# A change to a kernel

A Trainium2 kernel in raw Bass. Each change is traced through the code before it is run; then its result is given, and at the end why.

## The inputs

From the reference program:

~~~python
kernel_name = 'mk_gnn_resnorm_d2_gnn_r8_2a0757'
~~~

The reference program's inputs, by name, type and shape:

~~~text
x: float32 [12500, 128]
src: int32 [200000]
dst: int32 [200000]
edge_attr_128: float32 [200000, 128]
L0_gnn_W_l: float32 [128, 128]
L0_gnn_W_r: float32 [128, 128]
L0_gnn_att: float32 [4, 32]
L0_gnn_bias: float32 [128]
L0_gnn_ln_gamma: float32 [128]
L0_gnn_ln_beta: float32 [128]
L1_gnn_W1: float32 [128, 128]
L1_gnn_b1: float32 [128]
L1_gnn_W2: float32 [128, 128]
L1_gnn_b2: float32 [128]
~~~

## The kernel

This version passes the check below. Parts that the changes do not touch are left out, as marked.

~~~python
from contextlib import ExitStack
import concourse.bass as bass
from concourse import mybir
F32 = mybir.dt.float32
I32 = mybir.dt.int32
ALU = mybir.AluOpType
ACT = mybir.ActivationFunctionType
AX = mybir.AxisListType
P = 128
D = 128
H = 4
C = D // H
T = 8
G = P * T
U = 4
UP = 10
R = 5
HC = C + 1
WC = H * HC + H
NA = 48
# ... lines 21 to 25 left out
EXTRA = 0
LAST = 2
REAL = 12500
# ... lines 29 to 35 stand in the diff
    def __add__(self, n):
        return Group(self.j, self.c + n, self.u)
    def times(self, a, b=0):
        return a * self.c + b if self.j is None else self.j * (self.u * a) + (a * self.c + b)
    def use(self, a, b, ring=U):
        at = a * (self.c // ring) + b
        return at if self.j is None else self.j * (a * (self.u // ring)) + at
    def at_least(self, n):
        return self.j is not None or self.c >= n
def node_loop(eng, pairs, stages):
    def steps(j, numbers):
        for c in numbers:
            for stage, lag in stages:
                if j is not None or 0 <= c - lag < pairs:
                    stage(Group(j, c - lag, UP))
    steps(None, range(UP))
    with eng.Fori(0, pairs // UP - 1) as j:
        steps(j, range(UP, 2 * UP))
    steps(None, range(pairs, pairs + max(lag for _, lag in stages)))
def sweep(eng, groups, step, ends=None, layer=0, back=1):
# ... lines 56 to 67 left out
def walk(eng, tag, groups, step, back, extra=0, wants=()):
# ... lines 69 to 95 left out
def wait_alone(eng, waits, sem, value):
    eng.wait_ge(sem, value)
    eng.sem_inc(waits, 1)
class Chain:
    def __init__(self, eng, sem):
        self.eng, self.sem, self.base, self.n = eng, sem, 0, 0
    def at(self, base, n=0):
        self.base, self.n = base, n
    def mark(self, ins):
        self.n += 1
        ins.then_inc(self.sem, 1)
    def link(self, ins):
        self.mark(ins)
        self.eng.wait_ge(self.sem, self.base + self.n)
def build(nc, a, out, edges, groups, blocks):
    nodes, real = blocks * P, REAL
    pairs = blocks // 2
# ... lines 113 to 120 left out
    with ctx:
# ... lines 122 to 126 left out
        xr_table = nc.dram_tensor("xr_table", (nodes + P, D), F32, kind="Internal").ap()
        sums_table = nc.dram_tensor("sums_table", (nodes + P, WC), F32, kind="Internal").ap()
        e_table = nc.dram_tensor("e_table", (nodes, H), F32, kind="Internal").ap()
# ... lines 130 to 135 left out
        node_id = sb("node_id", [P, blocks])
# ... lines 137 to 139 left out
        att_col = sb("att_col", [P, 1])
        att_heads = sb("att_heads", [P, NA])
# ... lines 142 to 148 left out
        ends_i = sb("ends_i", [1, 2 * groups], I32)
        firsts = sb("firsts", [P, groups])
        first_f = sb("first_f", [1, groups])
        ones = sb("ones", [1, P])
        spans = sb("spans", [1, 2 * groups], I32)
        starts = sb("starts", [1, groups + EXTRA + 2], I32)
        spots = groups // U + LAST
        homes = sb("homes", [1, spots + 2], I32)
        xr = sb("xr", [P, blocks + 1, D])
        sums = sb("sums", [P, blocks, WC])
        e_self = sb("e_self", [P, blocks, H])
        src_idx = [sb(f"src_idx{s}", [P, T], I32) for s in range(U)]
        dst_near = [sb(f"dst_near{s}", [P, T + 2], I32) for s in range(U)]
        dst_row = [sb(f"dst_row{s}", [P, G + T], I32) for s in range(U)]
# ... lines 163 to 167 left out
        prod = sb("prod", [P, T, D])
        wmsg = [sb(f"wmsg{s}", [P, T, WC]) for s in range(2)]
        win = sb("win", [P, WC])
        dst_big, dst_rel = [sb(f"dst_big{s}", [P, T + 2]) for s in range(2)], sb("dst_rel", [P, T])
# ... lines 172 to 178 left out
        r_exp, first_node = sb("r_exp", [P, H]), sb("first_node", [P, U])
# ... lines 180 to 198 left out
        firsts_bank = pA[0][:, 0:groups]
# ... lines 200 to 202 left out
        def S(name):
            if name not in sems:
                sems[name] = nc.alloc_semaphore(name)
            return sems[name]
        def end_phase(*kept):
            ending = [n for n in sems if n not in kept]
            nc.clear_and_free_semaphores([sems[n] for n in ending])
            nc.all_engine_barrier()
            for n in ending:
                del sems[n]
# ... lines 213 to 216 left out
        xr_rows = xr_table[0:nodes, :].rearrange("(q p b) d -> p q (b d)", b=2, p=P)
# ... lines 218 to 227 left out
        ring_c = (slots(node_of[0]) + slots(node_of[1]))[0:R]
        ring_d = (slots(dst_row[0]) + slots(dst_row[1]))[0:R]
        ring_e = (slots(dst_row[2]) + slots(dst_row[3]))[0:R]
        def split(t):
            return t[:, :, :].rearrange("p (q b) k -> p q b k", b=2)
        xr_pair, e_self_pair, sums_pair = split(xr[:, 0:blocks, :]), split(e_self), split(sums)
        xr_of = xr[:, 0:blocks, :].rearrange("p (q b) d -> p q (b d)", b=2)
        def heads_of(t):
            return t.rearrange("p b (h c) -> p b h c", h=H)
        def two(t):
            return t[:, :].unsqueeze(1).to_broadcast([P, 2, D])
        with nc.Block() as block:
            @block.sync
            def _(sp):
                for t, n in ((w_lr[:, 0:D], "W_l"), (w_lr[:, DW:DW + D], "W_r")):
                    sp.dma_start(t, a[n]).then_inc(S("products_in"), 16)
                def load(q):
                    if q.at_least(2 * R):
                        sp.wait_ge(S("x_taken"), q.times(1, 1 - 2 * R))
                    s = q.c % (2 * R)
# ... lines 248 to 262 stand in the diff
                pool.memset(ident[:, :], 0.0).then_inc(S("ident0"), 1)
                pool.wait_ge(S("ident0"), 1)
                pool.affine_select(out=ident[:, :], in_=ident[:, :], compare_op=ALU.not_equal, fill=1.0,
                                   base=0, pattern=[[-1, P]], channel_multiplier=1).then_inc(S("ident_ready"), 1)
# ... lines 267 to 272 stand in the diff
                    pool.tensor_tensor(e_of, e_of, ring_w[q.c % R][:, :, D:DW], ALU.add).then_inc(S("e_made"), 1)
                node_loop(pool, pairs, [(add_linear, 0)])
            @block.tensor
            def _(pe):
                pe.wait_ge(S("ident_ready"), 1)
                def across(q):
                    pe.wait_ge(S(f"x_in{q.c % (2 * R)}"), q.use(16, 16, 2 * R))
                    if q.at_least(2):
                        pe.wait_ge(S("xT_ready"), q.times(1, -1))
                    for b in range(2):
                        ins = pe.transpose((pT1, pT2)[q.c % 2][:, b * P:(b + 1) * P], ring_x[q.c % (2 * R)][:, b, :],
                                           ident[:, :])
                    ins.then_inc(S("x_taken"), 1)
                def product(q):
                    pe.wait_ge(S("xT_ready"), q.times(1, 1))
                    if not q.at_least(1):
                        pe.wait_ge(S("products_in"), 32)
                        pe.wait_ge(S("linear_ready"), 1)
                    if q.at_least(2):
                        pe.wait_ge(S("xr_ready"), q.times(1, -1))
                        pe.wait_ge(S("self_added"), q.times(1, -1))
                    for b in range(2):
# ... lines 295 to 303 stand in the diff
                act.dma_start(att_col[:, :], a["att"].rearrange("(p o) -> p o", o=1)).then_inc(S("att_in"), 16)
                act.preload_act_table_set("natural_log_exp_and_others")
                act.wait_ge(S("eps_made"), 1)
                act.activation(warm[:, :], eps[:, :], ACT.Copy).then_inc(S("act_ready"), 1)
                ends = a["dst"][1:1 + groups * G].rearrange("(o g e) -> o g e", o=1, e=G)
                end_of = ends_i[:, :].rearrange("o (g k) -> o g k", k=2)
# ... lines 310 to 317 stand in the diff
                    n = min(P, nodes - first)
                    act.dma_start(x1_table[first:first + n, :], win[0:n, 0:D]).then_inc(S("pad_out"), 16)
                def copy_xT(q):
                    act.wait_ge(S("x_taken"), q.times(1, 1))
                    pT = (pT1, pT2)[q.c % 2]
                    act.activation(ring_a[q.c % R], pT[:, 0:2 * P].rearrange("p (b n) -> p b n", b=2), ACT.Copy)\
                       .then_inc(S("xT_ready"), 1)
                def copy_out(q):
                    s = q.c % R
                    act.wait_ge(S("lr_ready"), q.times(1, 1))
                    if q.at_least(R):
                        act.wait_ge(S(f"xl_out{s}"), q.use(16, 0, R))
                        act.wait_ge(S("e_made"), q.times(1, 1 - R))
# ... lines 331 to 333 left out
                node_loop(act, pairs, [(copy_xT, 0), (copy_out, 1)])
                act.wait_ge(S("act_ready"), 1)
                act.wait_ge(S("pad_out"), 16 + 16 * -(-(nodes - real) // P))
            @block.vector
            def _(v):
                done = 0
                def link(ins):
                    nonlocal done
                    done += 1
                    ins.then_inc(S("node_chain"), 1)
                    v.wait_ge(S("node_chain"), done)
                v.memset(eps[:, :], EPS).then_inc(S("eps_made"), 1)
                v.memset(win[:, :], 0.0).then_inc(S("zeros_ready"), 1)
                v.wait_ge(S("att_in"), 32)
                v.wait_ge(S("products_in"), 32)
                att_part = relu_h[0][:, 0, :]
                link(v.tensor_tensor(att_part, w_lr[:, 0:D], att[:, :], ALU.mult))
                link(v.tensor_reduce(w_lr[:, D:DW], att_part.rearrange("p (h c) -> p h c", h=H), AX.X, ALU.add))
                link(v.tensor_scalar(w_lr[:, D:DW], w_lr[:, D:DW], GAT_SLOPE, None, ALU.mult))
                v.sem_inc(S("linear_ready"), 1)
                link(v.tensor_scalar(att[:, :], att[:, :], 1.0 - GAT_SLOPE, None, ALU.mult))
# ... lines 355 to 360 left out
                v.memset(carry_b[:, :], -BIG)
                v.wait_ge(S("iota_ready"), 2)
# ... lines 363 to 402 stand in the diff
                    v.wait_ge(S("xr_ready"), n)
                    r = lr_bank[q.c % 2][:, :, DW:DW + D]
                    v.tensor_tensor(h_self, ring_w[q.c % R][:, :, 0:D], r, ALU.add).then_inc(S("self_added"), 1)
                    v.wait_ge(S("self_added"), n)
                    v.scalar_tensor_tensor(h_self, h_self, 0.0, two(att), ALU.max, ALU.mult).then_inc(S("self_weighed"), 1)
                def sum_self(q):
                    v.wait_ge(S("self_weighed"), q.times(1, 1))
# ... lines 410 to 419 stand in the diff
            if "xl" in tables:
                for s in range(R):
                    eng.wait_ge(S(f"xl_out{s}"), 16 * (pairs // R))
# ... lines 423 to 431 left out
        def sums_of(k0, k1):
            return msets[:, k0:k1, at_sums:at_sums + 2 * WC].rearrange("p f (b k) -> p f b k", b=2)
# ... lines 434 to 473 left out
        def load_sums(act, start, k, landed):
            act.dma_start(piece(k, at_sums, 2 * WC), at_rows(sums_table, act, start, WC)).then_inc(S(landed), 16)
# ... lines 476 to 522 left out
        def variances(v, k0, k1, tag, n):
# ... lines 524 to 531 left out
            v.tensor_scalar(st[:, :, :, 8], st[:, :, :, 7], EPS, None, ALU.add).then_inc(S(f"{tag}_var_eps"), 1)
# ... lines 533 to 535 left out
        def refine(v, k0, k1, tag, n):
# ... lines 537 to 539 left out
            v.tensor_tensor(square, guess, guess, ALU.mult).then_inc(S(f"{tag}_square"), 1)
            v.wait_ge(S(f"{tag}_square"), n)
            v.scalar_tensor_tensor(square, square, -0.5, st[:, :, :, 8], ALU.mult, ALU.mult).then_inc(S(f"{tag}_error"), 1)
            v.wait_ge(S(f"{tag}_error"), n)
            v.scalar_tensor_tensor(guess, square, 1.5, guess, ALU.add, ALU.mult).then_inc(S(f"{tag}_root"), 1)
# ... lines 545 to 551 left out
            sp.dma_start(dst_near[s][:, 0:n + 2], bass.AP(a["dst"].tensor, g.times(G), [[n, P], [1, n + 2]]))\
              .then_inc(S(f"near_in0{s}"), 16)
            sp.dma_start(dst_row[s][:, 0:n * P + 2], bass.AP(a["dst"].tensor, g.times(G), [[0, P], [1, n * P + 2]]))\
              .then_inc(S(f"row_in0{s}"), 16)
        def load_sources(sp, g):
            s, n = g.c % U, tiles(g)
            sp.wait_ge(S("src_taken0"), g.times(1, 2))
            sp.dma_start(src_idx[s][:, 0:n], bass.AP(a["src"].tensor, g.times(G), [[n, P], [1, n]]))\
              .then_inc(S(f"src_in0{s}"), 16)
        with nc.Block() as block:
            @block.sync
            def _(sp):
                base, n, n_more, home = (sp.alloc_register(r) for r in ("sp_base", "sp_n", "sp_n_more", "sp_home"))
                sp.reg_mov(n_more, 0)
                def window(first):
                    rows_at = sp.snap(first, min_val=0, max_val=nodes - 1)
                    return bass.AP(xr_table.tensor, rows_at * D, [[D, P], [1, D]])
                def step(g, near):
                    if g.j is None and g.c >= groups:
                        return
                    if merge_phase(g) == 3:
                        m = merge_of(g)
                        sp.load([home], homes[0:1, bass.ds(m.times(1), 1)])
                        wait_alone(sp, sp_waits, S("e_out"), 16)
                        wait_alone(sp, sp_waits, S("m_residual"), m.times(1, 1))
                        load_rows(sp, home, 0, "m_rows_in")
                    s = g.c % U
# ... lines 579 to 584 stand in the diff
                    def further():
                        sp.reg_add(base, base, P)
                        sp.reg_add(n_more, n_more, 1)
# ... lines 588 to 595 stand in the diff
                for k in range(LAST):
                    load_rows(sp, last_homes[k], 1 + k, "last_rows_in")
                for s in range(BACK):
                    sp.wait_ge(S(f"rows_free0{s}"), groups // U + 1)
                    sp.dma_start(src_idx[s][:, :], bass.AP(a["src"].tensor, s * G, [[T, P], [1, T]]))\
                      .then_inc(S(f"src_in1{s}"), 16)
            @block.gpsimd
            def _(pool):
                tables_stored(pool, ("xl",))
                def gather(s, n):
                    for t in range(n):
                        pool.indirect_dma_start(rows[s][:, t, 0:DW], None, xl_table[:, :],
                                                bass.IndirectOffsetOnAxis(ap=src_idx[s][:, t:t + 1], axis=0))\
                            .then_inc(S(f"gathered0{s}"), 16)
                with pool.Fori(0, groups // U - 1) as j:
                    for s in range(U):
                        wait_alone(pool, pool_waits, S(f"src_in0{s}"), j * 16 + 16)
                        wait_alone(pool, pool_waits, S(f"rows_free0{s}"), j + 1)
                        gather(s, T)
                for s in range(U):
                    wait_alone(pool, pool_waits, S(f"src_in0{s}"), 16 * (groups // U))
# ... lines 617 to 619 left out
            def _(pe):
# ... lines 621 to 625 left out
                pe.sem_inc(S("xr_more_used"), 1)
                pe.sem_inc(S("node_more_used"), 1)
                pe.sem_inc(S("edge_more_used"), 1)
                pe.sem_inc(S("m_residual"), 1)
# ... lines 630 to 637 left out
                def targets(g, span):
# ... lines 639 to 643 left out
                    def further():
# ... lines 645 to 650 left out
                        pe.sem_inc(S("node_more_used"), 1)
# ... lines 652 to 669 left out
                def sum_up(g, span):
# ... lines 671 to 677 left out
                    def further():
# ... lines 679 to 682 left out
                        pe.sem_inc(S("summed"), 1)
# ... lines 684 to 704 left out
                def step(g, near):
# ... lines 706 to 728 left out
                    if g.at_least(1):
# ... lines 730 to 732 left out
                    if not g.at_least(1):
                        turn_pens(g + 1).then_inc(S("first_turned"), 1)
                    if g.at_least(1):
# ... lines 736 to 738 left out
                sweep(pe, groups, step, spans)
            @block.scalar
            def _(act):
                n, n_win, n_out, node = (act.alloc_register(r) for r in ("act_n", "act_n_win", "act_n_out", "act_node"))
                act.reg_mov(n_win, 0)
                act.reg_mov(n_out, 0)
# ... lines 745 to 758 stand in the diff
                def next_home(m):
                    act.load([home], homes[0:1, bass.ds(m.times(1, 1), 1)])
                def merge_exp(m, k0, k1):
# ... lines 762 to 766 left out
                def merge_out(m, k, start):
                    act.wait_ge(S("m_b_offset"), m.times(1, 1))
                    act.wait_ge(S("x1_out"), m.times(16, 16))
# ... lines 770 to 778 stand in the diff
                        act.wait_ge(S("h_ready"), g.times(2, half + 1))
                        act.activation(relu_h[0][:, k:to, :], ph[0][:, k:to, :], ACT.Relu, scale=1.0 - GAT_SLOPE)\
                           .then_inc(S("relu_ready"), 1)
# ... lines 782 to 784 left out
                def keep(g, span, between):
                    def visit(k):
# ... lines 787 to 789 left out
                        act.wait_ge(S("win_out"), count(n_out))
                        act.activation(win[:, :], pA[k][:, 0:WC], ACT.Copy).then_inc(S("win_ready"), 1)
                        if k == 0 and not (g.j is None and g.c + 2 >= groups):
# ... lines 793 to 796 left out
                        at = act.snap(node, min_val=0, max_val=nodes - 1)
                        act.dma_start(bass.AP(sums_table.tensor, at * WC, [[WC, P], [1, WC]]), win[:, :])\
                           .then_inc(S("win_out"), 16)
# ... lines 800 to 812 left out
                def enlarge(g):
                    act.wait_ge(S(f"near_in0{g.c % U}"), g.use(16, 16))
                    n = tiles(g) + 2
                    act.activation(dst_big[g.c % 2][:, 0:n], dst_near[g.c % U][:, 0:n], ACT.Copy, scale=BIG).then_inc(S("big_made"), 1)
# ... lines 817 to 829 left out
                def step(g, near):
# ... lines 831 to 843 left out
                    if not (g.j is None and g.c + 1 >= groups):
# ... lines 845 to 847 left out
                    def exp_now():
                        if not (g.j is None and g.c >= groups):
# ... lines 850 to 856 left out
                    if g.at_least(1):
                        keep(g + -1, near(g + -1), exp_now)
                    else:
# ... lines 860 to 865 stand in the diff
                    if merge_phase(g) == 4:
                        merge_out(merge_of(g), 0, home)
                        next_home(merge_of(g))
                sweep(act, groups, step, spans)
                last_homes = act_last[:] = [act.alloc_register(f"act_home{k}") for k in range(LAST)]
                act.load(last_homes, homes[0:1, spots - LAST:spots])
                act.reg_add(n_out, n_out, 16)
                wait_alone(act, act_waits, S("win_out"), count(n_out))
# ... lines 874 to 876 left out
            def _(v):
# ... lines 878 to 882 left out
                for s in range(U):
                    v.sem_inc(S(f"rows_free0{s}"), 1)
                v.sem_inc(S("dst_taken0"), U)
                v.sem_inc(S("src_taken0"), U)
# ... lines 887 to 896 stand in the diff
                    first, to = first_node[:, s:s + 1], tiles(g) * P
                    ids = dst_row[s][:, 1:1 + to].rearrange("n (p t) -> n p t", t=tiles(g))
                    def further():
# ... lines 900 to 902 left out
                        v.tensor_scalar(first, first, float(P), None, ALU.add).then_inc(S("more_chain"), 1)
                        v.wait_ge(S("more_chain"), count(n_hide))
                        v.tensor_scalar(in_tiles(node_more, tiles(g)), ids, first, None, ALU.is_equal).then_inc(S("node_more_made"), 1)
# ... lines 906 to 908 left out
                    v.tensor_tensor(last_node[:, s:s + 1], first, dst_row[s][:, to:to + 1], ALU.is_equal)
                def pens_of(g):
                    return step_pen if tiles(g) == T else last_step_pen
                def prepare(g):
                    big, n = dst_big[g.c % 2], tiles(g)
                    v.wait_ge(S("big_made"), g.times(1, 1))
                    v.tensor_tensor(by_head(pens_of(g), n)[:, :, 1:n], big[:, 1:n].unsqueeze(1).to_broadcast([P, H, n - 1]),
                                    big[:, 2:n + 1].unsqueeze(1).to_broadcast([P, H, n - 1]), ALU.subtract)\
# ... lines 917 to 921 left out
                def maxima(g):
# ... lines 923 to 926 left out
                    v.tensor_tensor(by_head(logit, n), by_head(products, n), linear, ALU.add).then_inc(S("logits_made"), 1)
# ... lines 928 to 930 left out
                    v.tensor_tensor_scan(run[:, 0:H * n][:, ::-1], pens[:, :0:-1], fwd[:, 0:H * n][:, ::-1], -BIG,
                                         ALU.add, ALU.max).then_inc(S("run_ready"), 1)
                def weigh(g):
# ... lines 934 to 936 left out
                    v.tensor_tensor(heads[:, :, :, 0:C], rows[s][:, 0:n, 0:D].rearrange("p t (h c) -> p t h c", h=H),
                                    weights[:, :, 0:n].rearrange("p h t -> p t h").unsqueeze(3).to_broadcast([P, n, H, C]), ALU.mult)\
                     .then_inc(S(f"rows_free0{s}"), 1)
                def carry(g):
                    if g.at_least(1):
# ... lines 942 to 944 left out
                        v.tensor_tensor(by(carried), by(pick), r_exp[0:1, :].unsqueeze(2).to_broadcast([1, H, HC]),
                                        ALU.mult).then_inc(S("carried_made"), 1)
                        v.wait_ge(S("carried_made"), g.times(1, 1))
                        v.tensor_tensor(first_message, first_message, carried[:, 0:H * HC], ALU.add)
                def across(g):
# ... lines 950 to 952 left out
                    v.tensor_tensor_scan(carry_f[:, 1:P + 1], row_pen[:, 0, :], pT1[0:H, 0:P], carry_f[:, 0:1],
                                         ALU.add, ALU.max)
                    v.tensor_tensor_scan(carry_b[:, P - 1::-1], row_pen[:, 1, ::-1], pT1[0:H, 2 * P - 1:P - 1:-1],
# ... lines 956 to 962 stand in the diff
                                                        near_row.unsqueeze(1).to_broadcast([P, n_of, P]), ALU.is_equal)
                    def further():
# ... lines 965 to 968 left out
                        v.tensor_scalar(dst_rel[:, 0:n_of], dst_rel[:, 0:n_of], -float(P), None, ALU.add)\
# ... lines 970 to 973 left out
                def shift(g):
# ... lines 975 to 978 left out
                    v.tensor_tensor(from_fn, back[:, 0:H].unsqueeze(2).to_broadcast([P, H, n]),
                                    pen_first[g.c % 2][:, 0:n].unsqueeze(1).to_broadcast([P, H, n]), ALU.add)
                    soft.link(v.tensor_tensor(from_bn, back[:, H:2 * H].unsqueeze(2).to_broadcast([P, H, n]),
                                              pen_last[g.c % 2][:, 0:n].unsqueeze(1).to_broadcast([P, H, n]), ALU.add))
# ... lines 983 to 1015 left out
                def clear_neighbours(m):
                    n = (blocks + 1) * P - m.c * clear if m.j is None else clear
                    v.tensor_copy(neigh_t[:, bass.ds(m.times(clear), min(n, clear))], zero[:, :].to_broadcast([P, min(n, clear)]))
                def step(g, near):
                    last = g + -1
                    more = not (g.j is None and g.c >= groups)
# ... lines 1022 to 1028 stand in the diff
                    if not (g.j is None and g.c + 1 >= groups):
                        further_one_hots(g + 1, near(g + 1))
                    if g.at_least(1):
# ... lines 1032 to 1034 left out
                    if not (g.j is None and g.c + 2 >= groups):
                        first_of(g + 2)
                    if g.at_least(1):
                        edge_one_hot(last, near(last))
                    if not (g.j is None and g.c + 1 >= groups):
# ... lines 1040 to 1075 left out
        with nc.Block() as block:
# ... lines 1077 to 1085 left out
            def _(act):
# ... lines 1087 to 1092 left out
                for f in range(LAST):
                    wait_alone(act, act_waits, S("last_made"), 1 + f)
                    wait_alone(act, act_waits, S("x1_out"), 16 * (spots - LAST + 1 + f))
                    act.dma_start(at_rows(x1_table, act, act_last[f], D), piece(1 + f, at_out)).then_inc(S("x1_out"), 16)
                wait_alone(act, act_waits, S("x1_out"), 16 * spots + 16)
                n64 = act.alloc_register("act_n64")
                act.reg_mov(n64, 64)
                def rest_scales(start, n, n16):
# ... lines 1101 to 1104 left out
                    act.sem_inc(S("rest_ready"), 1)
# ... lines 1106 to 1118 left out
            def _(v):
# ... lines 1120 to 1154 left out
                def rest_steps(start, n, n16):
                    links = [0]
                    def link(ins):
                        links[0] += 1
                        ins.then_inc(S(f"rest_link{links[0]}"), 1)
                        wait_alone(v, v_waits, S(f"rest_link{links[0]}"), n())
                    wait_alone(v, v_waits, S("rest_ready"), n())
                    link(weights_in(v, 0, 1, link))
                    v.sem_inc(S("rest_exp_in"), 1)
# ... lines 1164 to 1196 left out
        with nc.Block() as block:
            @block.sync
            def _(sp):
                sp.dma_start(dst_all[:, 0:groups - 1, :], bass.AP(a["dst"].tensor, 1, [[T, P], [G, groups - 1], [1, T]]))\
                  .then_inc(S("dsts_in"), 16)
                sp.dma_start(dst_all[:, groups - 1, 0:tiles_of_last],
                             bass.AP(a["dst"].tensor, 1 + (groups - 1) * G, [[tiles_of_last, P], [1, tiles_of_last]]))\
# ... lines 1204 to 1207 left out
                def load(g):
                    s, n = g.c % U, tiles(g)
                    sp.wait_ge(S("neigh_summed"), g.times(1, 1))
                    if g.at_least(BACK):
                        sp.dma_start(src_idx[s][:, 0:n], bass.AP(a["src"].tensor, g.times(G), [[n, P], [1, n]]))\
                          .then_inc(S(f"src_in1{s}"), 16)
                    for p, parts, w in [(0, P, T)] if n == T else shares_of_last:
                        src = bass.AP(a["edge_attr"].tensor, g.times(G * D, p * n * D), [[n * D, parts], [1, w * D]])
                        sp.dma_start(attr[s][p:p + parts, 0:w, :].rearrange("p t d -> p (t d)"), src).then_inc(S(f"attr_in{s}"), 16)
# ... lines 1217 to 1244 left out
            def _(pe):
                n, n_sum = pe.alloc_register("pe1_n"), pe.alloc_register("pe1_n_sum")
                pe.reg_mov(n_sum, 0)
                pe.sem_inc(S("neigh_summed"), U)
# ... lines 1249 to 1254 left out
                pe.sem_inc(S("x1_used"), U)
                pe.sem_inc(S("z_made"), 2)
# ... lines 1257 to 1301 left out
            def _(act):
                act.sem_inc(S("normed"), 1)
                act.sem_inc(S("rows_out"), 32)
# ... lines 1305 to 1335 left out
                act.sem_inc(S("left_done"), 1)
                def finish_left(start, n, n16):
# ... lines 1338 to 1347 left out
                    act.sem_inc(S("left_done"), 1)
                left_over(act, "act1l", finish_left, left, P)
            @block.vector
            def _(v):
# ... lines 1352 to 1354 left out
                v.sem_inc(S("added"), U)
                v.sem_inc(S("hT_made"), 1)
                v.sem_inc(S("act_made"), 1)
# ... lines 1358 to 1361 left out
                v.tensor_tensor(rel_all[:, groups - 1, 0:tiles_of_last], dst_all[:, groups - 1, 0:tiles_of_last],
                                firsts[:, groups - 1:groups].to_broadcast([P, tiles_of_last]), ALU.subtract).then_inc(S("rel_made"), 1)
# ... lines 1364 to 1374 left out
                def mark_further(g, span):
                    def further():
                        v.reg_add(n_sum, n_sum, 1)
                        v.reg_add(at, at, P)
                        v.tensor_scalar(rel_more[:, 0:tiles(g)], rel_more[:, 0:tiles(g)], -float(P), None, ALU.add).then_inc(S("rel_more"), 1)
# ... lines 1380 to 1382 left out
                        v.tensor_tensor(nodes_from(at), nodes_from(at), more_bank, ALU.add).then_inc(S("more_added"), 1)
# ... lines 1384 to 1388 left out
                def add(g, span):
# ... lines 1390 to 1393 left out
                def hidden(of, start, ready):
                    v.scalar_tensor_tensor(of, across_bank, 2.0, nodes_from(start), ALU.mult, ALU.add).then_inc(S(ready), 1)
                def leaky_of(of, ready):
                    v.scalar_tensor_tensor(of, of, MLP_SLOPE, z_bank, ALU.mult, ALU.max).then_inc(S(ready), 1)
# ... lines 1398 to 1448 left out
def kernel(**inputs):
# ... lines 1450 to 1453 left out
    src, dst = np.asarray(inputs["src"]), np.asarray(inputs["dst"])
    n, edges = x.shape[0], src.shape[0]
    blocks = -(-(n + 1) // (2 * UP * P)) * 2 * UP
    groups = -(-edges // (U * G)) * U
# ... lines 1458 to 1477 left out
~~~

## The check

Each version is built for the chip and then run in the instruction-level simulator with its race detector on. The run must end, and the outputs must be finite and agree with the reference within bounds. A version can fail by a data race, a semaphore race, a deadlock, NaN or inf, wrong values, a read of memory that it has not written, or a refusal by the build. The simulator fills memory that was never written with NaN and refuses most reads of bytes that still belong to an earlier tile.

## Change 1, to the kernel above

~~~diff
--- before.py
+++ after.py
@@ -29,7 +29,7 @@
 SPAN = 2 * P
 LAG = 1
 BACK = 3
-AHEAD = 1
+AHEAD = 2
 class Group:
     def __init__(self, j, c, u=U):
         self.j, self.c, self.u = j, c, u
@@ -248,15 +248,15 @@
                     sp.dma_start(ring_x[s], x_pair[q.times(1)]).then_inc(S(f"x_in{s}"), 16)
                 def store(q):
                     s = q.c % R
+                    if q.j is None and q.c < AHEAD:
+                        sp.dma_start(src_idx[q.c][:, :], bass.AP(a["src"].tensor, q.c * G, [[T, P], [1, T]]))\
+                          .then_inc(S(f"src_in0{q.c}"), 16)
                     sp.wait_ge(S("xl_ready"), q.times(1, 1))
                     sp.dma_start(xl_pair[q.times(1)], ring_w[s]).then_inc(S(f"xl_out{s}"), 16)
-                    if s == R - 1:
+                    if s == R - 1 and q.c % UP < R:
                         sp.wait_ge(S("xr_ready"), q.times(1, 1))
                         sp.dma_start(xr_rows[:, bass.ds(q.times(1, 1 - R), R), :], xr_of[:, bass.ds(q.times(1, 1 - R), R), :])\
                           .then_inc(S("xr_out"), 16)
-                for g in range(AHEAD):
-                    sp.dma_start(src_idx[g][:, :], bass.AP(a["src"].tensor, g * G, [[T, P], [1, T]]))\
-                      .then_inc(S(f"src_in0{g}"), 16)
                 node_loop(sp, pairs, [(load, 0), (store, 7)])
             @block.gpsimd
             def _(pool):
@@ -267,6 +267,26 @@
                 pool.iota(iota_i[:, :], pattern=[[1, P]], base=0, channel_multiplier=0).then_inc(S("iota_ready"), 1)
                 pool.iota(ids_i[:, :], pattern=[[P, blocks]], base=0, channel_multiplier=1)\
                     .then_inc(S("iota_ready"), 1)
+                link = Chain(pool, S("const_chain")).link
+                pool.wait_ge(S("ends_in"), 32)
+                ends_f, behind = (prod[:, :, :].rearrange("p t d -> p (t d)")[0:1, k:k + n] for k, n in ((0, 2 * groups), (512, groups - 1)))
+                firsts_f, lasts_f = (ends_f.rearrange("o (g k) -> o g k", k=2)[:, :, k] for k in range(2))
+                pool.memset(ones[:, :], 1.0)
+                link(pool.tensor_copy(ends_f, ends_i[:, :]))
+                pool.memset(ends_f[:, 0:1], 0.0)
+                pool.memset(ends_f[:, 2 * groups - 1:2 * groups], float(real - 1))
+                link(pool.tensor_scalar(behind, lasts_f[:, 0:groups - 1], 1.0, None, ALU.add))
+                link(pool.tensor_tensor(firsts_f[:, 1:groups], firsts_f[:, 1:groups], behind, ALU.subtract))
+                link(pool.tensor_scalar(firsts_f[:, 1:groups], firsts_f[:, 1:groups], 0.0, None, ALU.min))
+                link(pool.tensor_tensor(firsts_f[:, 1:groups], firsts_f[:, 1:groups], behind, ALU.add))
+                pool.tensor_copy(first_f[:, :], firsts_f).then_inc(S("first_ready"), 1)
+                link(pool.tensor_tensor(lasts_f, lasts_f, firsts_f, ALU.subtract))
+                pool.tensor_copy(spans[:, :], ends_f)
+                pool.wait_ge(S("att_in"), 32)
+                link(pool.memset(att_heads[:, :], 0.0))
+                for h in range(H):
+                    link(pool.tensor_copy(att_heads[C * h:C * (h + 1), h:h + 1], att_col[C * h:C * (h + 1), :]))
+                pool.sem_inc(S("consts_made"), 1)
                 def add_linear(q):
                     pool.wait_ge(S("self_summed"), q.times(1, 1))
                     e_of = e_self_pair[:, q.times(1)]
@@ -295,9 +315,10 @@
                         ins = pe.matmul(lr_bank[q.c % 2][:, b, 0:DW + D], ring_a[q.c % R][:, b, :], w_lr[:, :],
                                         start=True, stop=True)
                     ins.then_inc(S("lr_ready"), 1)
+                    if q.j is None and q.c == 8:
+                        pe.wait_ge(S("first_ready"), 1)
+                        pe.matmul(firsts_bank, ones[:, :], first_f[:, :], start=True, stop=True).then_inc(S("first_spread"), 1)
                 node_loop(pe, pairs, [(across, 0), (product, 1)])
-                pe.wait_ge(S("first_ready"), 1)
-                pe.matmul(firsts_bank, ones[:, :], first_f[:, :], start=True, stop=True).then_inc(S("first_spread"), 1)
             @block.scalar
             def _(act):
                 act.dma_start(att[:, :], a["att"].partition_broadcast(P)).then_inc(S("att_in"), 16)
@@ -310,8 +331,6 @@
                 with nc.allow_non_contiguous_dma(reason="one number of each group"):
                     act.dma_start(end_of[:, :, 0:1], ends[:, :, 0:1]).then_inc(S("ends_in"), 16)
                     act.dma_start(end_of[:, 0:groups - 1, 1:2], ends[:, 0:groups - 1, G - 1:G]).then_inc(S("ends_in"), 16)
-                    act.dma_start(end_of[:, groups - 1:groups, 1:2],
-                                  a["dst"][edges:edges + 1].rearrange("(o g e) -> o g e", o=1, e=1)).then_inc(S("ends_in"), 16)
                 act.wait_ge(S("zeros_ready"), 1)
                 act.dma_start(xr_table[nodes:nodes + P, :], win[:, 0:D]).then_inc(S("pad_out"), 16)
                 for first in range(real, nodes, P):
@@ -363,40 +382,6 @@
                 v.tensor_copy(node_row[:, :], iota_i[:, :])
                 link(v.tensor_copy(node_id[:, :], ids_i[:, :]))
                 link(v.tensor_scalar(first_row[:, :], node_row[0:1, :], 0.0, None, ALU.is_equal))
-                v.wait_ge(S("ends_in"), 48)
-                pair_of = [t[:, :].rearrange("o (g k) -> o g k", k=2) for t in (ends_i, spans)]
-                link(v.tensor_copy(spans[:, :], ends_i[:, :]))
-                v.memset(ones[:, :], 1.0)
-                v.tensor_copy(first_f[:, :], pair_of[0][:, :, 0]).then_inc(S("first_ready"), 1)
-                link(v.tensor_tensor(pair_of[1][:, :, 1], pair_of[0][:, :, 1], pair_of[0][:, :, 0], ALU.subtract))
-                link(v.tensor_scalar(pair_of[1][:, :, 1], pair_of[1][:, :, 1], 7, None, ALU.arith_shift_right))
-                passed, limits, step_on = (prod[:, :, :].rearrange("p t d -> p (t d)")[0:1, k:k + groups + EXTRA] for k in (0, 256, 512))
-                v.memset(limits, -float(real))
-                v.memset(step_on, -float(P))
-                link(v.memset(starts[:, 0:1], 0))
-                link(v.tensor_scalar(limits[:, 0:groups - 1], first_f[:, 1:groups], -1.0, None, ALU.mult))
-                link(v.tensor_tensor_scan(passed, step_on, limits, 0.0, ALU.add, ALU.max))
-                v.tensor_scalar(starts[:, 1:groups + EXTRA], passed[:, 0:groups + EXTRA - 1], -float(nodes - P), -1.0,
-                                ALU.max, ALU.mult)
-                rest = starts[:, groups + EXTRA + 1:groups + EXTRA + 2]
-                link(v.tensor_scalar(rest, passed[:, groups + EXTRA - 1:groups + EXTRA], float(real + P - 1), None, ALU.add))
-                link(v.tensor_scalar(rest, rest, 7, None, ALU.arith_shift_right))
-                link(v.tensor_scalar(starts[:, groups + EXTRA:groups + EXTRA + 1], passed[:, groups + EXTRA - 1:groups + EXTRA],
-                                     -1.0, None, ALU.mult))
-                passed, limits, step_on = (prod[:, :, :].rearrange("p t d -> p (t d)")[0:1, k:k + spots] for k in (768, 832, 896))
-                v.memset(limits, -float(real))
-                v.memset(step_on, -float(SPAN))
-                link(v.memset(homes[:, 0:1], 0))
-                link(v.tensor_scalar(limits[:, 0:groups // U], first_f[:, 0:groups:U], -1.0, None, ALU.mult))
-                link(v.tensor_tensor_scan(passed, step_on, limits, 0.0, ALU.add, ALU.max))
-                v.tensor_scalar(homes[:, 1:spots], passed[:, 0:spots - 1], -float(nodes - SPAN), -1.0, ALU.max, ALU.mult)
-                rest = homes[:, spots + 1:spots + 2]
-                link(v.tensor_scalar(rest, passed[:, spots - 1:spots], float(real + SPAN - 1), None, ALU.add))
-                link(v.tensor_scalar(rest, rest, 8, None, ALU.arith_shift_right))
-                link(v.tensor_scalar(homes[:, spots:spots + 1], passed[:, spots - 1:spots], -1.0, None, ALU.mult))
-                link(v.memset(att_heads[:, :], 0.0))
-                for h in range(H):
-                    link(v.tensor_copy(att_heads[C * h:C * (h + 1), h:h + 1], att_col[C * h:C * (h + 1), :]))
                 def hidden_self(q):
                     n = q.times(1, 1)
                     h_self = ring_d[q.c % R]
@@ -410,10 +395,12 @@
                     v.tensor_reduce(e_self_pair[:, q.times(1)], heads_of(ring_d[q.c % R]), AX.X, ALU.add)\
                      .then_inc(S("self_summed"), 1)
                 node_loop(v, pairs, [(hidden_self, 0), (sum_self, 1)])
-                v.wait_ge(S("e_made"), pairs)
+                v.wait_ge(S("consts_made"), 1)
+                span_counts = spans[:, :].rearrange("o (g k) -> o g k", k=2)[:, :, 1]
+                v.tensor_scalar(span_counts, span_counts, 7, None, ALU.arith_shift_right)
                 v.wait_ge(S("first_spread"), 1)
                 v.tensor_copy(firsts[:, :], firsts_bank)
-        end_phase("xr_out", *[f"xl_out{s}" for s in range(R)], *[f"src_in0{g}" for g in range(AHEAD)])
+                v.wait_ge(S("e_made"), pairs)
         def tables_stored(eng, tables):
             if "xr" in tables:
                 eng.wait_ge(S("xr_out"), 16 * (pairs // R))
@@ -579,6 +566,8 @@
                     load_group(sp, g)
                     span = near(g)
                     if not g.at_least(1):
+                        for q in range(R, pairs, UP):
+                            sp.dma_start(xr_rows[:, q:q + R, :], xr_of[:, q:q + R, :]).then_inc(S("xr_out"), 16)
                         tables_stored(sp, ("xr", "xl"))
                     sp.dma_start(xr_win[s][:, :], window(span[0])).then_inc(S(f"xr_in{s}"), 16)
                     sp.reg_mov(base, span[0])
@@ -588,8 +577,12 @@
                         wait_alone(sp, sp_waits, S("xr_more_used"), sp.snap(n_more, min_val=1, max_val=1 << 20))
                         sp.dma_start(xr_more[:, :], window(base)).then_inc(S("xr_more_in"), 16)
                     further_windows(sp, n, span, further)
-                    if not (g.j is None and g.c + AHEAD >= groups):
-                        load_sources(sp, g + AHEAD)
+                    if g.at_least(AHEAD - 1) and not (g.j is None and g.c + 1 >= groups):
+                        load_sources(sp, g + 1)
+                    if not g.at_least(1):
+                        sp.wait_ge(S("homes_made"), 1)
+                        sp.dma_start(e_table.rearrange("(q p b) h -> p q (b h)", p=P, b=2),
+                                     e_self[:, :, :].rearrange("p (q b) h -> p q (b h)", b=2)).then_inc(S("e_out"), 16)
                 sweep(sp, groups, step, spans)
                 last_homes = [sp.alloc_register(f"sp_home{k}") for k in range(LAST)]
                 sp.load(last_homes, homes[0:1, spots - LAST:spots])
@@ -745,14 +738,11 @@
                 count = lambda r: act.snap(r, min_val=1, max_val=1 << 20)
                 home = act.alloc_register("act_home")
                 act.sem_inc(S("x1_out"), 16)
-                act.load([home], homes[0:1, 0:1])
                 for t, of in ((bias, "bias"), (gamma, "gamma"), (beta, "beta"), (b2, "b2")):
                     act.dma_start(t[:, :], a[of].partition_broadcast(P)).then_inc(S("late_in"), 16)
                 for t, of in ((w1, "W1"), (w2, "W2")):
                     act.dma_start(t[:, :], a[of]).then_inc(S("late_in"), 16)
                 act.dma_start(b1[:, :], a["b1"].rearrange("(p o) -> p o", o=1)).then_inc(S("late_in"), 16)
-                act.dma_start(e_table.rearrange("(q p b) h -> p q (b h)", p=P, b=2),
-                              e_self[:, :, :].rearrange("p (q b) h -> p q (b h)", b=2)).then_inc(S("e_out"), 16)
                 def merge_load(m):
                     wait_alone(act, act_waits, S("win_out"), count(n_out) + 16)
                     load_sums(act, home, 0, "m_sums_in")
@@ -770,9 +760,13 @@
                     scaled(act, k, piece(k, at_out), out_of_bank[k]).then_inc(S("m_b_normed"), 1)
                     wait_alone(act, act_waits, S("m_b_normed"), m.times(1, 1))
                     act.dma_start(at_rows(x1_table, act, start, D), piece(k, at_out)).then_inc(S("x1_out"), 16)
-                zeros = bass.AP(sums_table.tensor, 0, [[WC, P], [P * WC, blocks + 1], [1, WC]])
-                act.dma_start(zeros, win[:, :].unsqueeze(1).to_broadcast([P, blocks + 1, WC]))\
-                   .then_inc(S("win_out"), 16)
+                pads = [(0, SPAN // P, P)] + [(real, (nodes + P - real) // P, P)]
+                pads.append((nodes + P - (nodes + P - real) % P, 1, (nodes + P - real) % P))
+                for first, deep, parts in pads:
+                    act.dma_start(bass.AP(sums_table.tensor, first * WC, [[deep * WC, parts], [WC, deep], [1, WC]]),
+                                  win[0:parts, :].unsqueeze(1).to_broadcast([parts, deep, WC])).then_inc(S("sums_padded"), 16)
+                act.wait_ge(S("sums_padded"), 16 * len(pads))
+                act.sem_inc(S("win_out"), 16)
                 def relu(g):
                     for half, k in enumerate(range(0, tiles(g), 4)):
                         to = min(k + 4, tiles(g))
@@ -860,6 +854,8 @@
                         exp_now()
                         act.wait_ge(S("first_turned"), 2)
                         take_pens()
+                        act.wait_ge(S("homes_made"), 1)
+                        act.load([home], homes[0:1, 0:1])
                     if later:
                         node_one_hot(g + 2)
                         enlarge(g + 2)
@@ -887,10 +883,38 @@
                 soft = Chain(v, S("soft_chain"))
                 v.tensor_copy(near_row, node_row[:, :]).then_inc(S("near_row_made"), 1)
                 v.wait_ge(S("near_row_made"), 1)
+                link = Chain(v, S("head_chain")).link
+                def homes_of_merges():
+                    passed, limits, step_on = (prod[:, :, :].rearrange("p t d -> p (t d)")[0:1, k:k + spots] for k in (768, 832, 896))
+                    v.memset(limits, -float(real))
+                    link(v.memset(step_on, -float(SPAN)))
+                    link(v.tensor_scalar(limits[:, 0:groups // U], first_f[:, 0:groups:U], -1.0, None, ALU.mult))
+                    link(v.tensor_tensor_scan(passed, step_on, limits, 0.0, ALU.add, ALU.max))
+                    link(v.tensor_scalar(limits, passed, float(SPAN), 0.0, ALU.add, ALU.min))
+                    v.tensor_scalar(homes[:, 0:spots], limits, -1.0, None, ALU.mult)
+                    rest = homes[:, spots + 1:spots + 2]
+                    link(v.tensor_scalar(rest, passed[:, spots - 1:spots], float(real + SPAN - 1), None, ALU.add))
+                    link(v.tensor_scalar(rest, rest, 8, None, ALU.arith_shift_right))
+                    link(v.tensor_scalar(homes[:, spots:spots + 1], passed[:, spots - 1:spots], -1.0, None, ALU.mult))
+                    v.sem_inc(S("homes_made"), 1)
+                def starts_of_steps():
+                    passed, limits, step_on = (prod[:, :, :].rearrange("p t d -> p (t d)")[0:1, k:k + groups + EXTRA] for k in (0, 256, 512))
+                    v.memset(limits, -float(real))
+                    v.memset(step_on, -float(P))
+                    link(v.memset(starts[:, 0:1], 0))
+                    link(v.tensor_scalar(limits[:, 0:groups - 1], first_f[:, 1:groups], -1.0, None, ALU.mult))
+                    link(v.tensor_tensor_scan(passed, step_on, limits, 0.0, ALU.add, ALU.max))
+                    v.tensor_scalar(starts[:, 1:groups + EXTRA], passed[:, 0:groups + EXTRA - 1], -float(nodes - P), -1.0,
+                                    ALU.max, ALU.mult)
+                    rest = starts[:, groups + EXTRA + 1:groups + EXTRA + 2]
+                    link(v.tensor_scalar(rest, passed[:, groups + EXTRA - 1:groups + EXTRA], float(real + P - 1), None, ALU.add))
+                    link(v.tensor_scalar(rest, rest, 7, None, ALU.arith_shift_right))
+                    link(v.tensor_scalar(starts[:, groups + EXTRA:groups + EXTRA + 1], passed[:, groups + EXTRA - 1:groups + EXTRA],
+                                         -1.0, None, ALU.mult))
                 def first_of(g):
                     s = g.c % U
                     v.wait_ge(S(f"row_in0{s}"), g.use(16, 16))
-                    v.tensor_tensor(first_node[:, s:s + 1], node_id[:, 0:1], dst_row[s][:, 1:2], ALU.add)\
+                    v.tensor_tensor(first_node[:, s:s + 1], node_id[:, 0:1], firsts[:, bass.ds(g.times(1), 1)], ALU.add)\
                      .then_inc(S("first_made"), 1)
                 def further_one_hots(g, span):
                     s = g.c % U
@@ -956,7 +980,7 @@
                                          -BIG, ALU.add, ALU.max).then_inc(S("carry_ready"), 1)
                 def edge_one_hot(g, span):
                     s, n_of = g.c % U, tiles(g)
-                    v.tensor_tensor(dst_rel[:, 0:n_of], dst_near[s][:, 1:n_of + 1], dst_row[s][:, 1:2].to_broadcast([P, n_of]),
+                    v.tensor_tensor(dst_rel[:, 0:n_of], dst_near[s][:, 1:n_of + 1], firsts[:, bass.ds(g.times(1), 1)].to_broadcast([P, n_of]),
                                     ALU.subtract).then_inc(S("dst_taken0"), 1)
                     wait_alone(v, v_waits, S("dst_taken0"), g.times(1, U + 1))
                     one_hot = lambda k: v.tensor_tensor(edge_of[k][:, 0:n_of, :], dst_rel[:, 0:n_of].unsqueeze(2).to_broadcast([P, n_of, P]),
@@ -1022,7 +1046,9 @@
                     if not g.at_least(1):
                         prepare(g)
                         first_of(g)
+                        homes_of_merges()
                         first_of(g + 1)
+                        starts_of_steps()
                         further_one_hots(g, near(g))
                     if more:
                         maxima(g)
~~~

### Trace

1. Hunks in order.
- `AHEAD` becomes 2.
- SP `store`: the `src_idx` loads move in for q.c = 0 and 1; half of the `xr_rows` stores are dropped (`xr_out`).
- Pool: takes over `ones`, `first_f`, `spans`, `att_heads`; uses `prod`, `const_chain`, `first_ready`, `consts_made`.
- PE: the `firsts_bank` matmul moves to q.c == 8.
- ACT: the third `ends_in` DMA is gone.
- Vector: the constant block is gone; the span shift, the copy of `firsts` and the `e_made` wait end the block; `end_phase` is gone.
- SP, block 2: remaining xr stores, `load_sources` guard, `e_table` store behind `homes_made`.
- ACT, block 2: `home` load moved; zeroing of `sums_table` shrunk to three pads (`sums_padded`).
- Vector, block 2: `homes_of_merges`, `starts_of_steps`, and `firsts` in `first_of` and `edge_one_hot`.

2. Sizes. For REAL = 12500, `blocks` = ceil(12501/2560)*20 = 100, so nodes = 12800 and pairs = 50. `groups` is a multiple of 4. The old scratch offsets 0, 256, 512 with length `groups` bound it at 256.

3. `store` has lag 7. The prefix gives q.c = 0..2, so both source loads are issued once. The loop gives 3..12 plus 10j for j = 0..3, the tail 43..49. With `s == R - 1 and q.c % UP < R`, stores happen at 4, 14, 24, 34 (q.c = 4) and at 44 in the tail: five stores, for pairs 0-4, 10-14, ..., 40-44. Block 2 adds `range(5, 50, 10)`: five more. `tables_stored` waits 16*(50//5) = 160 = 10*16. Coverage and count agree, and the five new stores precede that wait on SP.

4. Are the xr rows complete for the late stores? Vector waits `xr_ready` to n for every pair, before its part of the block ends. Ordering then rests on the end of `nc.Block()`. `end_phase` clears semaphores before its own barrier, which can only be sound if the block end already joins the engines; other engines could otherwise still be waiting on those semaphores. That supports the join remaining after the removal.

5. Does the missing clear leave stale counts? Block 1 names are `x_in*`, `x_taken`, `xT_ready`, `xl_ready`, `xr_ready`, `lr_ready`, `self_*`, `e_made`, `node_chain`, `const_chain`, `first_ready`, `first_spread`, `pad_out`, `att_in` and the like. Printed block 2 names include `near_in0*`, `row_in0*`, `xr_in*`, `first_made`, `first_turned`, `big_made`, `relu_ready`, `h_ready`, `win_out`, `e_out`, `head_chain`, `soft_chain`, `more_chain`. No printed name is shared except the intentionally kept `xl_out*`, `xr_out`, `src_in0*`. Left-out lines could share one; that stays open. The Trainium skill's page on development gives the 256 semaphores on the core, of which some are reserved; roughly 40 retained ones leave room by the printed names, though the full total cannot be formed.

6. Pool's constants. `ends_in` reaches 32 from the two remaining DMAs. The element `ends_i[2*groups-1]` now has no printed writer, yet `tensor_copy(ends_f, ends_i[:, :])` reads it. Does that fail? It is an I32 word, so a NaN fill pattern is read as an integer and converts to a finite float. The copy is linked, then `pool.memset(ends_f[:, 2 * groups - 1:...], float(real - 1))` replaces it. No NaN passes on. The stated simulator refuses bytes of an earlier tile and fills unwritten ones; the residue of risk is a stricter rule for unwritten reads.

7. Pool hazards. `ends_f` fills at most 512 floats and `behind` starts at 512 with groups-1 < 512, inside the 1024 of `prod`. `behind` reads `lasts_f[0:groups-1]`, not the last element. Each dependent step is linked. The unlinked memsets of both ends precede later linked operations, and Pool waits on the first of these links before anything reads the two words. The `att_heads` memset over all cores is linked before the per-head copies, which closes the cross-core hazard that page warns of. All operands are SBUF, so Pool may use them.

8. Can `prod` belong to a node ring? The old Vector code wrote `prod` before its node loop, with nothing printed holding back SP loads or ACT's ring writes, so those rings could not lie there. Vector's own ring is `ring_d` in `dst_row`. The ring definitions for the rest are left out, but this closes reasonably.

9. Deadlock in block 1? Pool's waits are on `ends_in` and `att_in`, both ACT DMAs issued before ACT's loop, and `iota_ready` is raised earlier. PE reaches q.c == 8 with j None exactly once (c = 9, lag 1); `first_ready` needs only Pool. ACT's `e_made` wait needs Pool to enter its loop, which it does. No cycle.

10. PSUM: the matmul now runs amid the node products. Is pA[0] shared? The layout is left out. A pair of products has 260 columns per block, 520 for two, so two banks per `lr_bank`, four in all; `pT1` and `pT2` take two more, leaving two for `pA`. That fits eight banks without sharing, though it is not proof.

11. Values. firsts[g] = min(dst first, last of g-1 plus 1), firsts[0] = 0, last = real-1. A gap such as last 130, next first 133 gives 131. Windows therefore tile all rows 0..12499, so the middle of `sums_table` needs no zeroing. `spans`, `first_f` and `firsts` come from the same values; `first_of` and `edge_one_hot` use `firsts`, while the xr window uses `span[0]`: consistent. In the last group `last_node` may be all zero, but no later group takes a carry.

12. Pads: rows 0..255; then real, depth 428//128 = 3, rows 12500..12883; then 12884 with 44 rows to 12927. The table has 12928 rows. `sums_padded` reaches 48 before `win_out` gets its 16, so no wait mixes increments.

13. Homes: a_k = min(a_(k-1)+256, first[4k]); the new home is max(a_k-256, 0) <= a_(k-1). Each merge covers a_(k-1)..a_k, all rows finished. With a_k < 256 it reads 0..255, zeroed by the pad and merged again later. The leftovers start at a_last with (real-a_last+255)>>8 spans. `x1_out` serialises the overlapping x1 stores.

14. Block 2 start. Vector at g = 0 needs `big_made` and `row_in00`, whose loads SP issues in `load_group` before waiting in `tables_stored` or for `homes_made`. It then raises `homes_made`; only afterwards does it wait `row_in01`. SP and ACT wait for `homes_made` at g = 0 and proceed. ACT's prior `first_turned` 2 also needs the pens of group 1. If Vector prepares group 1 after `further_one_hots`, it needs SP's step 1, reachable because `homes_made` precedes that. No cycle in the printed lines.

15. `load_sources`: groups 0 and 1 preloaded, g = 1 loads 2, g = groups-2 loads groups-1. `src_in0{s}` gets 16 per group as Pool waits `j * 16 + 16`. Closed.

16. Late xr stores against `clear_neighbours`: `neigh_t` has (blocks+1)*P columns, the size of `xr`, so it may alias it. SP issues `xr_win` of group 0 only after all `xr_out`, and `maxima(0)` rests on that window. A clear after it is ordered; its call site is left out, so a small risk remains.

17. Weighing: no printed line gives a certain fault. The riskiest new access is the read of the unwritten int32 word, closed by the `float(real - 1)` memset. Next are the unseen semaphore names and the possible alias of xr. The forecast is a pass.

Verdict before the run: it passes the check (chance of passing: 72 in 100).

### Result

The version read memory that it had not written, or went out of bounds.

~~~text
RuntimeError: Attempt to read data for sbuf tensor ends_i (id: 31) accessed memory that's partially uninitialized
~~~

## Trying a fix

The message says that a read of `ends_i` touched partly unwritten memory. `ends_i` has 2 * groups words. The first remaining load, `end_of[:, :, 0:1]`, writes every even word; the second, over `0:groups - 1`, writes the odd words up to 2 * groups - 3. The change deleted the third load, the only writer of word 2 * groups - 1, yet `pool.tensor_copy(ends_f, ends_i[:, :])` reads all words. Step 6 saw the gap but took the later memset to excuse it; the read itself is refused. The repair has to stop the copy one word short. The memset already supplies that word of `ends_f`, so bringing the load back would undo a saving for a value that is overwritten. No other printed line reads `ends_i`.

~~~diff
--- before.py
+++ after.py
@@ -273,5 +273,5 @@
                 firsts_f, lasts_f = (ends_f.rearrange("o (g k) -> o g k", k=2)[:, :, k] for k in range(2))
                 pool.memset(ones[:, :], 1.0)
-                link(pool.tensor_copy(ends_f, ends_i[:, :]))
+                link(pool.tensor_copy(ends_f[:, 0:2 * groups - 1], ends_i[:, 0:2 * groups - 1]))
                 pool.memset(ends_f[:, 0:1], 0.0)
                 pool.memset(ends_f[:, 2 * groups - 1:2 * groups], float(real - 1))
~~~

The copy now reads exactly the words that the two loads behind `ends_in` 32 write. The last word of `ends_f` comes from `float(real - 1)` before `lasts_f` is first read in full, with linked operations between. No semaphore count or space changes. What remains is what the early stop hid: semaphores kept without `end_phase`, the smaller zeroing of `sums_table`, and aliases in left-out lines. A pass is likelier than not. Chance of passing: 72 in 100.

The patched version passed the check.

The run confirms that the narrowed copy passes the whole check; it was not run on a chip. The patch cures the fault: the read of the unwritten word is gone, no wait is added, and nothing of the change is given up, the deleted third load included. No hunk was tested alone, so the lines left out and the dropped `end_phase` are covered only as part of that pass.

## Why change 1 failed

The rule is in the check's statement: a version can fail by a read of memory that it has not written, and here the copy's read was refused although its value is overwritten. Before the change the third DMA filled the last word, and the wait of `ends_in` for 48 covered it before the Vector engine read the tile.

By the code a chip would not be harmed (not run): the stray word lands in one entry of `ends_f`, the linked copy finishes before the memset, and nothing reads that entry in between. So the patch takes away a read that the check forbids; by the code it changes no result on a chip.

The trace in hindsight. Step 6 is where it went wrong. It had both facts, the missing writer and the full read, and then asked whether a NaN would spread. That assumed the check judges an unwritten read only by its effect. The check lists such a read as a failure in its own right, beside NaN and wrong values. The "stricter rule" left as a residue of risk was the stated one.

Step 17 repeats the error: it calls the read "closed by the `float(real - 1)` memset", but a write after a read cannot close it. Its sentence "no printed line gives a certain fault" is false for the same reason. The counts in steps 3 and 12 hold on recounting: five `xr_rows` stores in each block, and pads that end at row 12927. The patched version's pass agrees with them.

To carry over. When a change deletes or narrows a write to part of a tile, list which elements are still written before each remaining read and compare them with the full slice of that read. Under a checker that rejects unwritten reads, a later overwrite of the result does not excuse the read.
